# A change to a kernel

A Trainium2 kernel in raw Bass for eight cores. Each change is traced through the code before it is run; then its result is given, and at the end why.

## The inputs

From the reference program:

~~~python
kernel_name = 'mk_recurrent_d2_jaxref_r8_6f845b'
~~~

The reference program's inputs, by name, type and shape, before any split over the cores:

~~~text
L0_attn_x: float32 [4, 512, 256]
L0_attn_Wq: float32 [256, 256]
L0_attn_Wk: float32 [256, 256]
L0_attn_Wv: float32 [256, 256]
L0_attn_Wo: float32 [256, 256]
L0_attn_bo: float32 [256]
L0_ffn_gate_W_packed: int32 [2048, 128]
L0_ffn_gate_scales: float32 [2048, 8]
L0_ffn_up_W_packed: int32 [2048, 128]
L0_ffn_up_scales: float32 [2048, 8]
L0_ffn_down_W_packed: int32 [256, 1024]
L0_ffn_down_scales: float32 [256, 64]
L1_attn_w_q: float32 [256, 2048]
L1_attn_b_q: float32 [2048]
L1_attn_w_k: float32 [256, 2048]
L1_attn_b_k: float32 [2048]
L1_attn_w_v: float32 [256, 2048]
L1_attn_b_v: float32 [2048]
L1_attn_w_o: float32 [2048, 256]
L1_attn_b_o: float32 [256]
L1_ffn_gate_w: float32 [16, 256]
L1_ffn_expert_bias: float32 [16]
L1_ffn_w1: float32 [16, 256, 176]
L1_ffn_w2: float32 [16, 176, 256]
L1_ffn_w3: float32 [16, 256, 176]
L1_ffn_sw1: float32 [256, 352]
L1_ffn_sw2: float32 [352, 256]
L1_ffn_sw3: float32 [256, 352]
~~~

## The kernel

This version passes the check below. Parts that the changes do not touch are left out, as marked.

~~~python
from contextlib import ExitStack
import concourse.bass as bass
import numpy as np
from concourse import mybir
F32 = mybir.dt.float32
F16 = mybir.dt.float16
BF16 = mybir.dt.bfloat16
I32 = mybir.dt.int32
U16 = mybir.dt.uint16
U8 = mybir.dt.uint8
FP8 = mybir.dt.float8e3
ALU = mybir.AluOpType
ACT = mybir.ActivationFunctionType
AX = mybir.AxisListType
P = 128
B, T, D = 4, 512, 256
CORES = 8
SHARERS = CORES // B
NT = T // P
OWN = T // SHARERS
# ... lines 21 to 23 left out
H1, HD1 = 16, 128
# ... lines 25 to 50 left out
        self.sem, self.n = sem, 0
# ... lines 52 to 68 left out
class LayerNorm:
    def __init__(self, nc, ctx, tag, x, xT, ident, eps_tile, banks, interleaved, xn, parts):
        sb = lambda n, s, d: ctx.enter_context(nc.sbuf_tensor(f"{n}_{tag}", s, d))
        sem = lambda n: ctx.enter_context(nc.semaphore(f"{n}_{tag}"))
# ... lines 73 to 110 left out
    def vector_shift(self, dve, j):
# ... lines 112 to 115 left out
        dve.scalar_tensor_tensor(out=self.shift[:, pair], in0=self.mv[:, pair, 0], scalar=-1.0, in1=self.rstd[:, pair],
                                 op0=ALU.mult, op1=ALU.mult).then_inc(self.shift_done, 1)
    def normalise(self, eng, j):
        for t in (2 * j, 2 * j + 1):
            eng.tensor_scalar(self.xn[:, j, t % 2, :], self.x[:, t, :], self.mv[:, t, 0:1], self.rstd[:, t:t + 1],
                              ALU.subtract, ALU.mult).then_inc(self.xn_ready[j], 1)
    def high(self, dve, j):
        dve.wait_ge(self.xn_ready[j], 2)
        dve.tensor_copy(self.parts[:, j, 0], self.as_parts(j)).then_inc(self.hi_ready[j], 2)
    def low(self, eng, j):
        eng.wait_ge(self.xn_ready[j], 2)
        eng.wait_ge(self.hi_ready[j], 2)
        eng.tensor_tensor(self.parts[:, j, 1], self.as_parts(j), self.parts[:, j, 0],
                          ALU.subtract).then_inc(self.lo_ready[j], 1)
# ... lines 130 to 146 left out
def network(nc, A):
    ctx = ExitStack()
    with ctx:
        sb = lambda name, shape, dt, c=ctx: c.enter_context(nc.sbuf_tensor("s_" + name, shape, dt))
# ... lines 151 to 158 left out
        psum = [ctx.enter_context(nc.psum_tensor(f"bank{i}", [P, 512], F32)) for i in range(8)]
# ... lines 160 to 171 left out
STAGE = 1024
# ... lines 173 to 178 left out
        sb = lambda n, s, d: ctx.enter_context(nc.sbuf_tensor("fp4_" + n, s, d))
# ... lines 180 to 185 left out
def layer0(nc, A, x, xT, mine, ident, ident_b, zeros, eps_tile, fp4, wqk1, wv1, bqkv, psum):
    SC = HD0 ** -0.5
    with ExitStack() as c:
        sb = lambda n, s, d, cc=c: cc.enter_context(nc.sbuf_tensor("b0_" + n, s, d))
        sem = lambda n: c.enter_context(nc.semaphore("b0_" + n))
# ... lines 191 to 207 left out
        gsq, ga, gt, gb = (g4[:, i, :] for i in range(4))
        et, eb = g4[:, 0:2, :], g4[:, 2:4, :]
        gp = sb("gp", [P, T], F32)
        idle = sb("idle", [P, 1], F32)
        shift_rows = sb("shift_rows", [P, 2], F32)
        hT = sb("hT", [P, 2, 2, T], F16)
        early = ExitStack()
        qst = ex[:, :, :].rearrange("p a w -> p (a w)")[:, 0:DC * 3 * D].rearrange("p (c n) -> p c n", c=DC)
        ost = gp[:, :].rearrange("p (c n) -> p c n", c=DC)
        bost = stage[0:1, 0, 0:D]
        raw = sb("raw", [P, 2, 4, T], F16, early)
        pick = sb("pick", [P, 2, 2, P // HD0, 4, HD0], F16, early)
        xn = hT[:, :, :, :].rearrange("p a b t -> p (a b t)").bitcast(F32).rearrange("p (j t d) -> p j t d", j=2, d=D)
        xn_parts = sb("xn_parts", [P, 2, 2, 2, DC, P], F16, early)
        ln = LayerNorm(nc, early, "ln0", x, xT, ident, eps_tile, psum[4:6], True, xn, xn_parts)
        early.close()
# ... lines 224 to 230 left out
        ln1 = LayerNorm(nc, c, "ln1", x, xT, ident, eps_tile, psum[4:6], False, xn1, parts1)
# ... lines 232 to 234 left out
        X, O, GB, UB, FB = psum[0:3], psum[3], psum[4], psum[5], psum[6:8]
        TURN = O[:, :].bitcast(F16)
        def nm_bank(g):
            return TURN if g else FB[1][:, :].bitcast(F16)
# ... lines 239 to 252 left out
        st_mm, exp_done, p_hi, p_lo, av_mm, o_read, o_done = (
            sem(n) for n in ("st_mm", "exp_done", "p_hi", "p_lo", "av_mm", "o_read", "o_done"))
        o_lo, ot_mm, ot_done, wo_mm = (sem(n) for n in ("o_lo", "ot_mm", "ot_done", "wo_mm"))
        g_mm, u_mm, sq_r, ga_r, gt_r, gb_r, gp_r, h_hi, h_lo, d_mm = (
            sem(n) for n in ("g_mm", "u_mm", "sq", "ga", "gt", "gb", "gp", "h_hi", "h_lo", "d_mm"))
# ... lines 258 to 260 left out
        O_, GB_, UB_, FB0_, FB1_ = psum[3:8]
# ... lines 262 to 264 left out
        UNITS = [(m, half) for half in range(2) for m in range(3)]
        pieces = [("wqk", m) for m in range(2 * DC)] + [("wv", m) for m in range(DC)]
        PIECES_FROM = 12
        def piece_parts(i):
            w, m = pieces[i]
            cols = slice(0, STAGE)
            return (wqk1[:, m, 0, cols], wqk1[:, m, 1, cols]) if w == "wqk" else (wv1[:, 0, m, cols], wv1[:, 1, m, cols])
# ... lines 272 to 278 left out
        def w_target(u, nib):
            m, half = UNITS[u]
            cols = slice(half * HALF0, (half + 1) * HALF0)
            if m < 2:
                return wffn[m][:, 0, nib, cols], wffn[m][:, 1, nib, cols]
            v = wdown[:, :, :, :].rearrange("p a (j n) d -> p a n j d", n=2)
            j = slice(half * NCH0 // 4, (half + 1) * NCH0 // 4)
            return v[:, 0, nib, j, :], v[:, 1, nib, j, :]
        def unit_weights(eng, u, nib):
            m, half = UNITS[u]
            cols = slice(half * HALF0, (half + 1) * HALF0)
# ... lines 290 to 292 left out
            for a, target in enumerate(w_target(u, nib)):
                eng.tensor_tensor(target, shaped(fp4.code[:, nib, :].bitcast(F16)), shaped(fp4.scales[a][m][:, cols]),
                                  ALU.mult).then_inc(w_done, 1)
# ... lines 296 to 300 left out
        def hidden_lo(eng, s):
            eng.wait_ge(gp_r, s + 1)
            eng.wait_ge(h_hi, s + 1)
            eng.tensor_tensor(hT[:, s % 2, 1, :], gp[:, :], hT[:, s % 2, 0, :], ALU.subtract).then_inc(h_lo, 1)
        def add_to_x(eng, i):
            eng.wait_ge(e_q, i + 1)
            xv = x[:, 2 * i:2 * i + 2, :].rearrange("p t d -> p (t d)")
            eng.tensor_tensor(xv, xv, eb[:, i, :], ALU.add).then_inc(x_done[i], 1)
        def probs_hi(eng, h):
# ... lines 310 to 312 left out
            if h < P_HI_ON_ACT:
                ins = eng.activation(pT[:, h % 2, 0, :], ex[:, h % 2, :], ACT.Copy)
# ... lines 315 to 325 left out
        with nc.Block() as block:
            @block.sync
            def _(sp):
# ... lines 329 to 331 left out
                def load_codes(u):
                    m, half = UNITS[u]
                    cols = slice(half * HALF0, (half + 1) * HALF0)
                    if u >= LOADS:
                        sp.wait_ge(codes_loaded[u % LOADS], 16 * (u // LOADS))
                    sp.dma_start(fp4.codes[m][:, cols], A[f"codes{m}"][:, cols]).then_inc(codes_loaded[u % LOADS], 16)
                def spread_scales(u):
                    m, half = UNITS[u]
                    cols = slice(half * HALF0, (half + 1) * HALF0)
                    if u >= LOADS:
                        sp.wait_ge(scales_loaded[u % LOADS], 32 * (u // LOADS))
                    for a in range(2):
                        src = rows[a][m][:, cols].rearrange("g (r n) -> g r n", r=1).broadcast_to([GROUPS, SPREAD, HALF0])
                        sp.dma_start(fp4.scales[a][m][:, cols], src).then_inc(scales_loaded[u % LOADS], 16)
# ... lines 346 to 349 left out
                def stack(i):
# ... lines 351 to 353 left out
                    for par in range(2):
                        sp.dma_start((qs, ks)[i][64 * par:64 * par + STACK, 4:8, :],
                                     scr[i].rearrange("(m par) r t -> par r m t", par=2)[par]).then_inc(stacked, 16)
                def maxima_in(g):
                    sp.wait_ge(nmT_done, g + 1)
                    for par in range(2):
                        r = 64 * par + STACK
                        sp.dma_start(qs[r:r + 2, 2 * g:2 * g + 2, :].rearrange("a m (t q) -> a (m t) q", q=P),
                                     nmT[16 * par:16 * par + 16, g, :]).then_inc(nm_rows[g], 16)
# ... lines 363 to 405 left out
            def _(pool):
# ... lines 407 to 430 left out
                for i, (cols, loaded, count) in enumerate(((slice(0, 2 * D), qk_loaded, 16), (slice(2 * D, 3 * D), vo_loaded, 16))):
                    pool.wait_ge(loaded, count)
                    pool.wait_ge(qkvo_hi, i + 1)
                    pool.tensor_tensor(wqkv[:, 1, :, cols], qst[:, :, cols], wqkv[:, 0, :, cols],
# ... lines 435 to 439 left out
                for s in range(STEPS):
# ... lines 441 to 444 left out
                    if 0 <= h < H0:
                        pool.wait_ge(p_hi, h + 1)
                        pool.wait_ge(exp_done, 3 * h + 3)
                        pool.tensor_tensor(pT[:, h % 2, 1, :], ex[:, h % 2, :], pT[:, h % 2, 0, :],
                                           ALU.subtract).then_inc(p_lo, 1)
                add_to_x(pool, 0)
                ln1.low(pool, 0)
            @block.tensor
            def _(pe):
# ... lines 454 to 506 left out
                def weighted(h):
                    pe.wait_ge(p_lo, h + 1)
# ... lines 509 to 524 left out
                def hidden(m, s):
# ... lines 526 to 528 left out
                    if s:
                        pe.wait_ge((gb_r, gp_r)[m], s)
# ... lines 531 to 535 left out
                def down(s, tiles):
                    if s % 8 == 0:
                        pe.wait_ge(w_done, 4 * ((s // 8) * 3 + 3))
                    pe.wait_ge(h_lo, s + 1)
                    for t in tiles:
                        mm = split_product(pe, FB[t // 2][:, (t % 2) * D:(t % 2 + 1) * D],
                                           [[hT[:, s % 2, a, tile_cols(t)] for a in range(2)]],
                                           [[wdown[:, a, s, :] for a in range(2)]], False, False)
                    mm.then_inc(d_mm, 1)
# ... lines 545 to 552 left out
                for j in range(2):
                    fill(FB[0], START_FILL[j])
                    ln.tensor(pe, j)
                fill(FB[0], START_FILL[2])
# ... lines 557 to 596 left out
                for s in range(STEPS):
# ... lines 598 to 608 left out
                    if s == 1:
                        pe.wait_ge(tile_on_act, 6)
                        pe.wait_ge(nmT_done, 1)
                        for f2 in range(2):
                            pe.matmul(FB[f2][:, :], zeros[:, :], xT[:, 0, 0, :], start=True, stop=False, skip_group_check=True)
# ... lines 614 to 624 left out
                    if s == STEPS - 1:
# ... lines 626 to 645 left out
                        pe.wait_ge(gp_r, NCH0)
# ... lines 647 to 650 left out
                        for a in range(2):
                            for c2 in range(DC):
                                for j in range(2):
                                    for k in range(SHARERS):
                                        pe.matmul(FB[a][:, c2 * OWN + j * P:c2 * OWN + (j + 1) * P], parts1[:, j, a, k, c2, :],
# ... lines 656 to 659 left out
            def _(act):
                def maxima_out(g):
                    act.wait_ge(nm_mm, g + 1)
                    act.activation(nmT[:, g, :], nm_bank(g)[0:32, 0:P], ACT.Copy).then_inc(nmT_done, 1)
                def piece_hi(i):
                    act.wait_ge(a_loaded[i % 2], 16 * (i // 2 + 1))
                    act.activation(piece_parts(i)[0], stage[:, i % 2, :], ACT.Copy).then_inc(a_hi, 1)
                def unit_pack(u):
                    m, half = UNITS[u]
# ... lines 669 to 671 left out
                    act.activation(fp4.packed[:, u % 2, :],
                                   fp4.codes[m][:, half * HALF0:(half + 1) * HALF0].bitcast(U8)[:, 0:4 * HALF0:4],
                                   ACT.Copy).then_inc(pack_done, 1)
# ... lines 675 to 681 left out
                act.activation(fp4.each[:, :, :], fp4.each[:, :, :], ACT.Copy, scale=CODE_SCALE).then_inc(each_split[0], 1)
                act.wait_ge(each_split[0], 1)
                act.activation(fp4.each_hi[:, :, :], fp4.each[:, :, :], ACT.Copy).then_inc(each_split[0], 1)
                act.wait_ge(qk_loaded, 16)
                act.activation(wqkv[:, 0, :, 0:2 * D], qst[:, :, 0:2 * D], ACT.Copy).then_inc(qkvo_hi, 1)
# ... lines 687 to 689 left out
                act.activation(wqkv[:, 0, :, 2 * D:3 * D], qst[:, :, 2 * D:3 * D], ACT.Copy).then_inc(qkvo_hi, 1)
                def projected_hi(i):
                    kind, n, bank = QKV[i]
                    act.wait_ge(qkv_mm, i + 1)
                    if kind == "chunk":
                        ins = act.activation(raw[:, 0, n, :], bank[:, :], ACT.Copy, scale=SC if n < 2 else 1.0)
                    else:
                        ins = act.activation(vs[:, 2 * n:2 * n + 2, :, 0:HD0],
                                             bank[:, :].rearrange("p (t h d) -> p t h d", t=2, d=HD0), ACT.Copy)
                    ins.then_inc(qkv_hi, 1)
                def tile_out(i):
# ... lines 701 to 704 left out
                    else:
                        ins = act.activation(qs[:, row, :], TILE_BANKS[i][:, :], ACT.Copy)
# ... lines 707 to 716 left out
                act.activation(wo[:, 0, :, :], ost, ACT.Copy).then_inc(qkvo_hi, 1)
                projected_hi(5)
                act.activation(bo[:, 0, :], bost, ACT.Copy).then_inc(qkvo_hi, 1)
# ... lines 720 to 723 left out
                for k in range(SHARERS):
                    act.activation(own[:, k, :], ident[:, :], ACT.Copy, scale=mine[:, k:k + 1]).then_inc(qkvo_hi, 1)
                for s in range(STEPS):
                    h = s - 1
                    if 0 <= h < H0:
                        if h >= 2:
                            act.wait_ge(p_lo, h - 1)
# ... lines 731 to 734 left out
                    if 0 <= f - 1:
                        act.wait_ge(gp_r, f)
                        if f - 1 >= 2:
                            act.wait_ge(d_mm, f - 2)
                        act.activation(hT[:, (f - 1) % 2, 0, :], gp[:, :], ACT.Copy).then_inc(h_hi, 1)
# ... lines 740 to 746 left out
                    if s == TURN_STEP:
                        act.wait_ge(ot_mm, 1)
                        act.activation(oT[:, 0, :, :].rearrange("p a t -> p (a t)"), TURN, ACT.Copy).then_inc(ot_done, 1)
# ... lines 750 to 758 left out
                    if 0 <= f < NCH0:
                        act.wait_ge(ga_r, f + 1)
                        if f:
                            act.wait_ge(gb_r, f)
                        act.activation(gt, ga, ACT.Tanh, scale=GELU_K * GELU_C).then_inc(gt_r, 1)
                    if s == STEPS - 1:
                        act.wait_ge(ot_mm, 2)
                        act.activation(oT[:, 1, :, :].rearrange("p a t -> p (a t)"), TURN, ACT.Copy).then_inc(ot_done, 1)
                for i in range(2):
                    act.wait_ge(d_mm, NCH0 + i)
                    act.activation(et[:, i, :], FB[i][:, :], ACT.Tanh, scale=0.5).then_inc(e_t, 1)
# ... lines 770 to 777 left out
            def _(dve):
# ... lines 779 to 789 left out
                def maxima(h):
                    g, par, m = h // 4, h % 2, h % 4 // 2
                    for b in range(3):
                        dve.wait_ge(m_mm, 3 * h + b + 1)
                        for i in BANKROWS[b]:
                            col = ROWPLACE[i][1]
                            w = (i + 1) * P
                            ins = dve.tensor_tensor_reduce(out=masked[:, b * T + col:b * T + col + w], in0=X[b][:, col:col + w],
                                                           in1=causal[:, T - w:T], scale=-1.0, scalar=-MASKED,
                                                           op0=ALU.add, op1=ALU.min,
                                                           accum_out=nm[:, g, par, m, i:i + 1])
                        ins.then_inc(max_done, 1)
                    if h % 4 == 3:
# ... lines 803 to 805 left out
                        done(dve.tensor_scalar(parts[:, :, 0, :], flat, 1.0 / SHIFT, None, ALU.mult))
                        done.wait(dve)
                        dve.scalar_tensor_tensor(out=parts[:, :, 1, :], in0=flat, scalar=1.0 / SHIFT, in1=parts[:, :, 0, :],
                                                 op0=ALU.mult, op1=ALU.subtract).then_inc(nmp_done, 1)
# ... lines 810 to 819 left out
                def output_end(hp):
                    done.wait(dve)
                    dve.tensor_tensor(osum[:, :, :, :], osum[:, :, :, :], o4[:, :, :, VLO:VCOL], ALU.add).then_inc(o_read, 1)
                    dve.wait_ge(o_read, hp + 1)
                    rec = orec[:, :, :].rearrange("p t (h a) -> p t h a", a=1).broadcast_to([P, NT, 2, HD0])
                    dve.tensor_tensor(o[:, :, 2 * hp * HD0:2 * (hp + 1) * HD0].rearrange("p t (h d) -> p t h d", d=HD0),
                                      osum[:, :, :, :], rec, ALU.mult).then_inc(o_done, 1)
                def output_parts(cc):
# ... lines 828 to 830 left out
                    half = o[:, :, cc * P:(cc + 1) * P]
                    done(dve.tensor_copy(oparts[:, 0], half))
                    done.wait(dve)
                    dve.tensor_tensor(oparts[:, 1], half, oparts[:, 0], ALU.subtract).then_inc(o_lo, 1)
                dve.wait_ge(made, 8)
                dve.tensor_reduce(out=shift_rows[:, 0:1], in_=ident[:, :].rearrange("p (b r) -> p b r", b=2)[:, :, STACK:P // 2],
                                  op=ALU.add, axis=AX.XY).then_inc(shift_made, 1)
                dve.wait_ge(shift_made, 1)
                dve.tensor_scalar(shift_rows[:, 1:2], shift_rows[:, 0:1], SHIFT, None, ALU.mult).then_inc(shift_made, 1)
# ... lines 840 to 845 left out
                ln.low(dve, 0)
                ln.high(dve, 1)
                ln.low(dve, 1)
                ln.copy_out(dve, 1)
                def projected_lo(i):
                    kind, n, bank = QKV[i]
                    dve.wait_ge(qkv_hi, i + 1)
                    if kind == "chunk":
                        ins = dve.scalar_tensor_tensor(out=raw[:, 1, n, :], in0=bank[:, :], scalar=SC if n < 2 else 1.0,
                                                       in1=raw[:, 0, n, :], op0=ALU.mult, op1=ALU.subtract)
# ... lines 856 to 871 left out
                for s in range(STEPS):
# ... lines 873 to 878 left out
                    if 0 <= f < NCH0:
# ... lines 880 to 882 left out
                        dve.scalar_tensor_tensor(out=ga, in0=gsq, scalar=1.0 / GELU_C, in1=GB[:, :],
                                                 op0=ALU.add, op1=ALU.mult).then_inc(ga_r, 1)
# ... lines 885 to 892 left out
                    if 0 <= f < NCH0:
                        dve.wait_ge(gt_r, f + 1)
                        if f:
                            dve.wait_ge(gp_r, f)
                        dve.scalar_tensor_tensor(out=gb, in0=gt, scalar=1.0, in1=GB[:, :],
                                                 op0=ALU.add, op1=ALU.mult).then_inc(gb_r, 1)
                        dve.wait_ge(u_mm, f + 1)
                        dve.wait_ge(gb_r, f + 1)
                        if f:
                            dve.wait_ge(h_lo, f)
                        else:
                            dve.wait_ge(qkvo_lo, 3)
                        dve.scalar_tensor_tensor(out=gp[:, :], in0=gb, scalar=0.5, in1=UB[:, :],
                                                 op0=ALU.mult, op1=ALU.mult).then_inc(gp_r, 1)
# ... lines 907 to 927 left out
                def twice_silu(i):
                    dve.wait_ge(e_t, i + 1)
                    dve.wait_ge(gp_r, NCH0)
                    done(dve.scalar_tensor_tensor(out=eb[:, i, :], in0=et[:, i, :], scalar=1.0, in1=FB[i][:, :],
                                                  op0=ALU.add, op1=ALU.mult))
                def gated(i):
                    dve.wait_ge(wo_mm, i + 1)
                    done.wait(dve)
                    dve.scalar_tensor_tensor(out=eb[:, i, :], in0=X[i][:, :], scalar=0.5, in1=eb[:, i, :],
                                             op0=ALU.mult, op1=ALU.mult).then_inc(e_q, 1)
# ... lines 938 to 951 left out
                ln1.low(dve, 1)
# ... lines 953 to 957 left out
class Experts:
    def __init__(self, nc, sb):
        self.w13 = [sb(f"w13_{m}", [P, 2, DC, HID1], F16) for m in range(2)]
        self.w2 = sb("w2", [P, 2, NCH1, D], F16)
        self.sel = sb("sel", [P, HID1], F16)
        self.share = sb("share", [P, OWN], F16)
class Pieces:
    def __init__(self, nc, ctx, A, wqk, wv, wo, experts):
        sem = lambda n: ctx.enter_context(nc.semaphore(n))
        self.A, self.wqk, self.wv, self.wo, self.experts = A, wqk, wv, wo, experts
        self.stage = ctx.enter_context(nc.sbuf_tensor("s_stage_pieces", [P, 2, PIECE1], F32))
        self.loaded = [sem(f"piece_loaded{i}") for i in range(2)]
        self.hi_done, self.lo_done = sem("piece_hi"), sem("piece_lo")
        w13 = [[("w13", m, cc, half) for m in range(2) for cc in range(DC)] for half in range(2)]
        w2 = [("w2", k) for k in range(len(W2ROWS))]
# ... lines 973 to 979 stand in the diff
        kind, k = self.order[i][0:2]
        A, full = self.A, self.stage[:, i % 2, :]
        if kind in ("wqk", "wv"):
            n = H1 * HD1 // 2
            src, full = A["wqk1" if kind == "wqk" else "wv1"][k * P:(k + 1) * P, n:2 * n], full[:, 0:n]
            hi, lo = ((self.wqk[:, k, a, n:2 * n] for a in range(2)) if kind == "wqk" else
                      (self.wv[:, a, k, n:2 * n] for a in range(2)))
        elif kind == "wo":
            src, full = A["wo1"][k * 4 * P:(k + 1) * 4 * P, :].rearrange("(h p) d -> p h d", p=P), full[:, 0:4 * D]
            hi, lo = (self.wo[:, a, 4 * k:4 * k + 4, :].rearrange("p h d -> p (h d)") for a in range(2))
        elif kind == "w13":
            cc, half = self.order[i][2:]
            cols = slice(half * PIECE1, (half + 1) * PIECE1)
            src = A[f"w{k}"][cc * P:(cc + 1) * P, cols]
            hi, lo = (self.experts.w13[k][:, a, cc, cols] for a in range(2))
# ... lines 995 to 1006 left out
    def high(self, act, i):
        act.wait_ge(self.loaded[i % 2], 16 * (i // 2 + 1))
        _, full, hi, _ = self.place(i)
        act.activation(hi, full, ACT.Copy).then_inc(self.hi_done, 1)
    def low(self, eng, i):
        eng.wait_ge(self.loaded[i % 2], 16 * (i // 2 + 1))
        eng.wait_ge(self.hi_done, i + 1)
        if i:
            eng.wait_ge(self.lo_done, i)
        _, full, hi, lo = self.place(i)
        eng.tensor_tensor(lo, full, hi, ALU.subtract).then_inc(self.lo_done, 1)
PAIRS = [list(range(n, min(n + 2, NCH1))) for n in range(0, NCH1, 2)]
PAIRS_AHEAD = (2, 2)
def expert_hidden(pe, experts, xo, psum, m, n):
    bank = psum[(0, 4)[m] + n % 2]
    for u, ch in enumerate(PAIRS[n]):
        mm = split_product(pe, bank[:, u * OWN:(u + 1) * OWN],
# ... lines 1024 to 1026 left out
def attention1(nc, A, xT, xo, mine, ident, ident_b, zeros, wqk, wv, wo, bqkv, experts, pieces, psum):
    SC = HD1 ** -0.5
    NI = H1
    KEYS = [BLOCK * (j + 1) for j in range(NO)]
    FILLS = (1, 0)
# ... lines 1032 to 1034 left out
    with ExitStack() as c:
        sb = lambda n, s, d: c.enter_context(nc.sbuf_tensor("a_" + n, s, d))
        sem = lambda n: c.enter_context(nc.semaphore("a_" + n))
        bq, bk, bv = bqkv
        bo = sb("bo", [1, 2, D], F16)
        qq = sb("qq", [P, 2, 2, OWN], F16)
# ... lines 1041 to 1048 left out
        at = sb("at", [P, 2, 2, OWN], F16)
        sees = [sb(f"sees{r}", [P, BLOCK], BF16) for r in range(SHARERS)]
        unseen = sb("unseen", [P, 2, BLOCK], BF16)
        SB, JB, AO, FB = psum[0:2], psum[4:6], psum[6], psum[7]
        VB = lambda n: psum[3] if n else AO
        KB = lambda n: psum[2] if n == 1 else JB[0]
        RB = psum[2]
        LOGITS, TURN = RB[:, OWN:OWN + NO * E], RB[:, 0:OWN].bitcast(F16)
# ... lines 1057 to 1059 left out
        SCORES = RB[:, OWN + NO * E:OWN + 2 * NO * E]
        score, biased_s, masked = (
            RB[:, OWN + k * NO * E:OWN + (k + 1) * NO * E].rearrange("p (t e) -> p t e", t=NO) for k in (1, 2, 3))
        gmax, grank = (RB[:, OWN + 4 * NO * E + k * NO * G:OWN + 4 * NO * E + (k + 1) * NO * G].rearrange(
            "p (t g) -> p t g", t=NO) for k in range(2))
        col = OWN + 4 * NO * E + 2 * NO * G
# ... lines 1066 to 1074 left out
        p_mm, p_hi, p_lo = ([sem(f"{n}_{e}") for n in "qkv"] for e in ("mm", "hi", "lo"))
        s_mm, biased, exp_done = sem("s_mm"), sem("bias_ready"), sem("exp_done")
        pn_hi, pn_lo = sem("pn_hi"), sem("pn_lo")
        p_turned = [sem(f"p_turned{par}") for par in range(2)]
# ... lines 1079 to 1085 left out
        def pieces_at(n):
            return [n + 2] if 0 <= n + 2 < pieces.early else []
        with nc.Block() as block:
            @block.gpsimd
            def _(pool):
# ... lines 1091 to 1112 left out
                for n in range(-2, NI):
                    if n + 2 < NI:
                        probs_lo(n + 2)
                    for i in pieces_at(n):
                        pieces.low(pool, i)
            @block.sync
            def _(sp):
# ... lines 1120 to 1128 left out
                for i in range(pieces.early + 2):
                    if 0 <= i - 2 < NI:
# ... lines 1131 to 1136 left out
                for par in range(2):
                    sp.wait_ge(p_turned[par], 16 * NI // 2)
            @block.tensor
            def _(pe):
                def project(h, j, bank):
                    if h == H1 // 2:
                        pe.wait_ge(pieces.lo_done, pieces.count("wqk", 1) if j < 2 else pieces.count("wv", 1))
                    if j < 2:
                        src, w = ((xo, OWN), (xT, T))[j]
                        mm = split_product(pe, bank[:, 0:w],
                                           [[wqk[:, j * DC + c2, a, h * P:(h + 1) * P] for a in range(2)] for c2 in range(DC)],
                                           [[src[:, a, c2, :] for a in range(2)] for c2 in range(DC)], True, True)
                    else:
                        for t in range(NT):
                            mm = split_product(pe, bank[:, t * P:(t + 1) * P],
                                               [[xT[:, a, c2, t * P:(t + 1) * P] for a in range(2)] for c2 in range(DC)],
                                               [[wv[:, a, c2, h * P:(h + 1) * P] for a in range(2)] for c2 in range(DC)],
                                               True, True)
                    mm.then_inc(p_mm[j], 1)
                def scores(n, f):
                    par, i = n % 2, FILLS[f]
# ... lines 1158 to 1160 left out
                    if f == 0:
                        pe.wait_ge(p_lo[0], n + 1)
                        pe.wait_ge(p_lo[1], n + 1)
                    split_product(pe, SB[f][:, 0:w], [[qq[:, par, a, i * P:(i + 1) * P] for a in range(2)]],
                                  [[kk[:, par, a, 0:w] for a in range(2)]], True, True).then_inc(s_mm, 1)
                def weighted(n):
                    par = n % 2
                    if n:
                        pe.wait_ge(ao_lo, n)
                    pe.wait_ge(p_lo[2], n + 1)
                    pe.wait_ge(p_turned[par], 16 * (n // 2 + 1))
                    for kb in range(NT):
                        if kb < NO:
                            rhs = [pt[:, par, a, kb:kb + 2 * NO - 1:NO, :] for a in range(2)]
                            out = AO[:, 0:OWN].rearrange("p (i q) -> p i q", i=NO)
                        else:
                            rhs = [pt[:, par, a, NO + kb, :] for a in range(2)]
                            out = AO[:, OWN - P:OWN]
                        mm = split_product(pe, out, [[vv[:, par, a, kb * P:(kb + 1) * P] for a in range(2)]],
                                           [rhs], kb == 0, kb == NT - 1)
                    mm.then_inc(av_mm, 1)
                def out_product(n):
# ... lines 1183 to 1185 left out
                    if n == 0:
                        pe.wait_ge(g_lo, 2)
                        pe.wait_ge(made, 9)
                        whole_bank_bias(pe, FB, experts.share[0:1, 0:P], bo)
                    for t in range(NO):
                        mm = split_product(pe, FB[:, t * D:(t + 1) * D],
# ... lines 1192 to 1194 left out
                for n in range(-3, NI + 1):
                    if n + 3 < NI and n != -2:
                        if n + 3 >= 2:
                            pe.wait_ge(p_lo[1], n + 3 if n > -1 else 1)
                        project(n + 3, 1, KB(n + 3))
# ... lines 1200 to 1211 left out
                    if n == -1:
                        project(0, 2, VB(0))
                    if n == -3:
                        pe.wait_ge(own_done, 2)
                    if 0 <= n + 2 < NI:
                        scores(n + 2, 0)
                        scores(n + 2, 1)
                    if n + 3 < NI:
                        if n + 3:
                            pe.wait_ge(p_lo[0], n + 3)
                        project(n + 3, 0, JB[1])
                    if n == -3:
                        project(1, 1, KB(1))
                    if n == NI - 3:
                        pe.wait_ge(pieces.lo_done, pieces.count("w13", 1, DC - 1, 0))
                        pe.wait_ge(p_lo[1], NI)
                        expert_hidden(pe, experts, xo, psum, 1, 0)
                    if n == NI - 2:
                        pe.wait_ge(p_lo[0], NI)
                        expert_hidden(pe, experts, xo, psum, 1, 1)
                    if n == NI - 1:
                        pe.wait_ge(biased, 2 * NI)
# ... lines 1234 to 1242 stand in the diff
                        out_product(n - 1)
            @block.scalar
            def _(act):
                def high(n, j):
                    act.wait_ge(p_mm[j], n + 1)
                    if j < 2:
                        dst, w = ((qq, OWN), (kk, T))[j]
                        if n >= 2:
                            act.wait_ge(s_mm, 2 * n - 2)
                        act.activation(dst[:, n % 2, 0, :], (JB[1], KB(n))[j][:, 0:w], ACT.Identity,
                                       bias=(bq, bk)[j][:, n:n + 1]).then_inc(p_hi[j], 1)
                    else:
                        if n >= 2:
                            act.wait_ge(av_mm, n - 1)
                        act.activation(vv[:, n % 2, 0, :], VB(n)[:, :], ACT.Copy).then_inc(p_hi[j], 1)
# ... lines 1258 to 1265 left out
                for n in range(-3, NI):
                    if n + 3 < NI:
                        high(n + 3, 1)
# ... lines 1269 to 1275 left out
                    if n + 3 < NI:
                        high(n + 3, 0)
                    if n == -2:
                        act.wait_ge(g_loaded, 32)
                        act.activation(wg[:, 0], wg32[:, :, :], ACT.Copy).then_inc(g_hi, 1)
                        act.activation(bo[:, 0, :], bost, ACT.Copy).then_inc(g_hi, 1)
                    if 0 < n + 2 < NI:
                        softmax_exp(n + 2, 0)
                        softmax_exp(n + 2, 1)
                    if 0 <= n < NI:
                        act.wait_ge(av_mm, n + 1)
# ... lines 1287 to 1294 stand in the diff
            def _(dve):
                step = Count(chain)
                def do(ins):
                    step(ins)
                    step.wait(dve)
                def copy_own_xn():
                    for a in range(2):
                        dve.tensor_copy(xo[:, a].rearrange("p c t -> p (c t)"), psum[6 + a][:, :]).then_inc(own_done, 1)
                def mask():
                    dve.wait_ge(made, 4)
                    do(dve.tensor_scalar(unseen[:, 0], sees[0][:, :], 0.0, None, ALU.mult))
                    do(dve.tensor_scalar(unseen[:, 1], sees[0][:, :], mine[:, 0:1], None, ALU.mult))
                    dve.scalar_tensor_tensor(out=unseen[:, 1], in0=sees[1][:, :], scalar=mine[:, 1:2], in1=unseen[:, 1],
                                             op0=ALU.mult, op1=ALU.add).then_inc(mask_done, 1)
                def low(n, j):
                    dve.wait_ge(p_hi[j], n + 1)
                    if j < 2:
                        dst, w = ((qq, OWN), (kk, T))[j]
                        dve.scalar_tensor_tensor(out=dst[:, n % 2, 1, :], in0=(JB[1], KB(n))[j][:, 0:w],
                                                 scalar=(bq, bk)[j][:, n:n + 1], in1=dst[:, n % 2, 0, :],
                                                 op0=ALU.add, op1=ALU.subtract).then_inc(p_lo[j], 1)
                    else:
                        dve.tensor_tensor(vv[:, n % 2, 1, :], VB(n)[:, :], vv[:, n % 2, 0, :],
                                          ALU.subtract).then_inc(p_lo[j], 1)
                def maxima(n, f):
# ... lines 1320 to 1327 left out
                    dve.tensor_tensor_reduce(out=ex[:, n % 2, PCOL[i]:PCOL[i] + w], in0=SB[f][:, 0:w],
                                             in1=unseen.rearrange("p a k -> p (a k)")[:, 2 * BLOCK - w:2 * BLOCK],
                                             scale=-SC, scalar=-MASKED, op0=ALU.add, op1=ALU.min,
                                             accum_out=nbias[:, n % 2, i:i + 1]).then_inc(biased, 1)
                def probs(n):
# ... lines 1333 to 1336 left out
                    for i in FILLS:
                        s = slice(PCOL[i], PCOL[i] + KEYS[i])
                        do(dve.tensor_scalar(ex[:, n % 2, s], ex[:, n % 2, s], rinv[:, n % 2, i:i + 1], None, ALU.mult))
                        dve.tensor_copy(pn[:, n % 2, 0, s], ex[:, n % 2, s]).then_inc(pn_hi, 1)
                def output_lo(n):
                    dve.wait_ge(ao_hi, n + 1)
                    dve.scalar_tensor_tensor(out=at[:, n % 2, 1, :], in0=AO[:, 0:OWN], scalar=bv[:, n:n + 1],
                                             in1=at[:, n % 2, 0, :], op0=ALU.add, op1=ALU.subtract).then_inc(ao_lo, 1)
                by_group = lambda ap: ap.rearrange("p t (g e) -> p t g e", g=G)
                sel_e = gsel[:, :, :].rearrange("p t (g a) -> p t g a", a=1).broadcast_to([P, NO, G, EG])
                def ties(value, copy, n, lower, eq):
# ... lines 1348 to 1351 left out
                    do(dve.tensor_tensor(eq, eq, low_, ALU.mult))
                def ranks(value, copy, n, cmp_, eq, rank):
# ... lines 1354 to 1356 left out
                    do(dve.tensor_tensor(eq, cmp_[:, :, :, :], eq, ALU.add))
                    do(dve.tensor_reduce(rank, eq, axis=AX.X, op=ALU.add))
                def expert_ranks(k):
                    low_ = lower_e[:, :, :]
                    for t in range(NO):
# ... lines 1362 to 1365 left out
                        if k == (0, 3)[t]:
                            do(dve.tensor_tensor(eeq, eeq, low_, ALU.mult))
                        if k == (1, 3)[t]:
                            do(dve.tensor_tensor(ecmp[:, :, :], other, mine_, ALU.is_gt))
                        if k == (1, 4)[t]:
                            do(dve.tensor_tensor(eeq, ecmp[:, :, :], eeq, ALU.add))
                        if k == (2, 4)[t]:
                            do(dve.tensor_reduce(rank[:, t, :], eeq, axis=AX.X, op=ALU.add))
                def route(part):
                    if part == 0:
# ... lines 1376 to 1378 left out
                        do(dve.tensor_scalar(score[:, :, :], score[:, :, :], 1.0, 0.5, ALU.add, ALU.mult))
                        bias_t = bias[:, :].rearrange("p (a e) -> p a e", a=1).broadcast_to([P, NO, E])
                        do(dve.tensor_tensor(biased_s[:, :, :], score[:, :, :], bias_t, ALU.add))
# ... lines 1382 to 1387 left out
                    if part == 3:
                        do(dve.tensor_scalar(gsel[:, :, :], grank[:, :, :], TOPK_G - 0.5, None, ALU.is_lt))
                        do(dve.tensor_tensor(by_group(masked[:, :, :]), by_group(biased_s[:, :, :]), sel_e, ALU.mult))
                        do(dve.tensor_scalar(gsel[:, :, :], grank[:, :, :], TOPK_G - 0.5, MASKED, ALU.is_ge, ALU.mult))
                    if part == 4:
                        do(dve.tensor_tensor(by_group(masked[:, :, :]), by_group(masked[:, :, :]), sel_e, ALU.add))
# ... lines 1394 to 1396 left out
                    if part == 10:
                        do(dve.tensor_scalar(rank[:, :, :], rank[:, :, :], TOPK - 0.5, None, ALU.is_lt))
                        do(dve.tensor_tensor(score[:, :, :], score[:, :, :], rank[:, :, :], ALU.mult))
                        do(dve.tensor_reduce(total[:, :], score[:, :, :], axis=AX.X, op=ALU.add))
                        do(dve.reciprocal(total[:, :], total[:, :]))
                    if part == 11:
                        tot = total[:, :].rearrange("p (t a) -> p t a", a=1).broadcast_to([P, NO, E])
                        do(dve.tensor_tensor(score[:, :, :], score[:, :, :], tot, ALU.mult))
# ... lines 1405 to 1409 left out
                for n in range(-3, NI):
                    if n + 3 < NI:
                        low(n + 3, 1)
                    if n == -3:
                        low(0, 0)
                        mask()
                    if n == SHARE_STEP:
                        dve.wait_ge(s_turned, 1)
                        dve.wait_ge(made, 10)
                        dve.tensor_copy(experts.share[0:SHARE_ROWS - 1, :], TURN[0:SHARE_ROWS - 1, 0:OWN]).then_inc(s_copied, 1)
                    if 0 <= n + 2 < NI:
                        maxima(n + 2, 0)
                    if n == -2:
                        maxima(0, 1)
                    if 0 < n + 3 < NI:
                        low(n + 3, 0)
                    if 0 < n + 2 < NI:
                        maxima(n + 2, 1)
                    if ROUTE_STEP <= n < ROUTE_STEP + ROUTE_PARTS:
                        route(n - ROUTE_STEP)
                    if 0 <= n + 2 < NI:
# ... lines 1431 to 1438 stand in the diff
        sb = lambda n, s, d: c.enter_context(nc.sbuf_tensor("m_" + n, s, d))
# ... lines 1440 to 1451 stand in the diff
        OWN_STEP = 9
        def pieces_at(n):
            i = pieces.early + n
            return [i] if i < len(pieces.order) else []
        def residual(eng, j):
            eng.wait_ge(e_g, j + 1)
            eng.wait_ge(x_chosen, 1)
            cols = slice(j * D, (j + 1) * D)
            eng.tensor_tensor(gt[:, 1, cols], gb[:, 1, cols], x_own[:, j, :], ALU.add).then_inc(e_x[j], 1)
        with nc.Block() as block:
            @block.sync
            def _(sp):
                for i in range(pieces.early + 2, len(pieces.order)):
                    pieces.load(sp, i)
                for j in range(NO):
                    sp.wait_ge(e_x[j], 1)
                    sp.dma_start(A["out"][j * P:(j + 1) * P, :], gt[:, 1, j * D:(j + 1) * D]).then_inc(stored, 16)
                sp.wait_ge(stored, NO * 16)
            @block.tensor
            def _(pe):
                def down(n):
                    pe.wait_ge(h_lo, n + 1)
# ... lines 1474 to 1476 left out
                    for u, ch in enumerate(PAIRS[n]):
                        for t in range(NO):
                            mm = split_product(pe, FB[:, t * D:(t + 1) * D],
                                               [[hT[:, n % 2, a, u * OWN + t * P:u * OWN + (t + 1) * P] for a in range(2)]],
                                               [[w2[:, a, ch, :] for a in range(2)]], False, False)
                    mm.then_inc(d_mm, 1)
                pe.matmul(FB[:, :], zeros[:, :], xT[:, 0, 0, :], start=True, stop=False, skip_group_check=True)
                for n in range(NP1):
                    par = n % 2
                    if PIECE1 // P in PAIRS[n]:
                        pe.wait_ge(pieces.lo_done, pieces.count("w13", 1, DC - 1, 1))
                    for m, (done, read) in enumerate(((g_mm, gb_r), (u_mm, gu_r))):
                        if n >= PAIRS_AHEAD[m]:
                            if n >= 2:
# ... lines 1491 to 1497 stand in the diff
                    mm.then_inc(c_mm, 1)
                    if n >= 2:
                        down(n - 2)
                for n in range(NP1 - 2, NP1):
                    down(n)
            @block.scalar
            def _(act):
                for n in range(NP1 + 1):
                    if n < NP1:
                        par, w = n % 2, width[n]
                        if n >= PAIRS_AHEAD[0]:
                            act.wait_ge(g_mm, n + 1 - PAIRS_AHEAD[0])
                        if n >= 2:
                            act.wait_ge(gp_r, n - 1)
                        act.activation(gt[:, par, 0:w], GB[par][:, 0:w], ACT.Tanh, scale=0.5).then_inc(gt_r, 1)
                    if n:
                        par, w = (n - 1) % 2, width[n - 1]
# ... lines 1515 to 1521 stand in the diff
                        x4 = x.rearrange("p (j s) d -> p j s d", s=SHARERS)
                        for k, part in enumerate((x_own, x_other)):
                            act.activation(part[:, :, :], x4[:, :, k, :], ACT.Copy, scale=mine[:, k:k + 1]).then_inc(x_scaled, 1)
                act.wait_ge(d_mm, NP1)
                act.activation(gt[:, 0, :], FB[:, :], ACT.Tanh, scale=0.5).then_inc(e_t, 1)
            @block.gpsimd
            def _(pool):
                for i in range(pieces.early, len(pieces.order)):
                    pieces.low(pool, i)
                pool.wait_ge(x_scaled, 2)
                pool.tensor_tensor(x_own[:, :, :], x_own[:, :, :], x_other[:, :, :], ALU.add).then_inc(x_chosen, 1)
                residual(pool, 0)
            @block.vector
# ... lines 1535 to 1541 stand in the diff
                    dve.wait_ge(gt_r, n + 1)
                    dve.scalar_tensor_tensor(out=gb[:, par, 0:w], in0=gt[:, par, 0:w], scalar=1.0, in1=GB[par][:, 0:w],
                                             op0=ALU.add, op1=ALU.mult).then_inc(gb_r, 1)
                    if n:
                        low(n - 1)
                    if n >= PAIRS_AHEAD[1]:
                        dve.wait_ge(u_mm, n + 1 - PAIRS_AHEAD[1])
                    dve.wait_ge(gb_r, n + 1)
                    dve.scalar_tensor_tensor(out=gt[:, par, 0:w], in0=gb[:, par, 0:w], scalar=0.5, in1=UB[par][:, 0:w],
# ... lines 1551 to 1568 stand in the diff
    import concourse.bacc as bacc
    from concourse.bass_utils import run_bass_kernel_spmd
    i = {k: np.asarray(v) for k, v in inputs.items()}
    def halves(w):
        return np.concatenate([w[0::2], w[1::2]], axis=0)
    def fp4(name):
        codes, scales = i[f"L0_ffn_{name}_W_packed"], i[f"L0_ffn_{name}_scales"]
        if name == "down":
            c = codes.T.reshape(8, P, D).transpose(1, 0, 2)
            s = scales.T.reshape(8, GROUPS, D).transpose(1, 0, 2)
        else:
# ... lines 1580 to 1593 left out
    for n in "qkv":
        host[f"b{n}1"] = i[f"L1_attn_b_{n}"].reshape(H1, HD1).T
# ... lines 1596 to 1619 left out
    aps["out"] = nc.dram_tensor("out_x", (OWN, D), F32, kind="ExternalOutput").ap()
# ... lines 1621 to 1624 left out
    for core in range(CORES):
        out[core // SHARERS, core % SHARERS::SHARERS] = r.results[core]["out_x"]
    return out
~~~

## The check

Each version is built for the chip and then run in the instruction-level simulator with its race detector on. The run must end, and the outputs must be finite and agree with the reference within bounds. A version can fail by a data race, a semaphore race, a deadlock, NaN or inf, wrong values, a read of memory that it has not written, or a refusal by the build. The simulator fills memory that was never written with NaN and refuses most reads of bytes that still belong to an earlier tile. The race detector takes semaphore waits and drains, with what follows from them, as order. Queue order serves between TensorE's matmuls and transposes, except in the row-tile case below; on another engine it does not order a compute instruction's write after an earlier compute instruction's read, whatever the distance. It also counts as data races, when nothing orders them, two engines on one PSUM bank and 32-partition quadrant, reads included; two matmuls from different row tiles of one tiling mode into one bank and quadrant; and two Pool instructions in which different Q7 cores both read or both write the same 16 partitions, the cores being counted from each operand's start partition. A wait on an engine's compute instruction covers its earlier compute instructions. Most reads of SBUF or PSUM bytes last written under another tensor's name are refused, padding included.

## Change 1, to the kernel above

~~~diff
--- before.py
+++ after.py
@@ -973,7 +973,7 @@
         self.order = ([("wo", 0)] + [("wqk", m) for m in (2, 3, 0, 1)] + [("wo", 1)] + [("wv", c) for c in range(DC)]
                       + [("wo", 2), ("wo", 3)] + w13[0] + w2[0:2])
         self.order += w13[1] + w2[2:]
-        self.early = H1
+        self.early = H1 + 2
     def count(self, *piece):
         return self.order.index(piece) + 1
     def place(self, i):
@@ -1234,9 +1234,10 @@
                         expert_hidden(pe, experts, xo, psum, 0, 0)
                     if 0 <= n < NI:
                         weighted(n)
-                    if 0 < n + 1 < NI:
-                        pe.wait_ge(p_lo[2], n + 1)
-                        project(n + 1, 2, VB(n + 1))
+                    if 0 < n + 2 < NI:
+                        if n + 2 >= 2:
+                            pe.wait_ge(p_lo[2], n + 2)
+                        project(n + 2, 2, VB(n + 2))
                     if 0 <= n - 1 < NI:
                         if n == NI:
                             expert_hidden(pe, experts, xo, psum, 0, 1)
@@ -1287,8 +1288,10 @@
                         if n >= 2:
                             act.wait_ge(wo_mm, n - 1)
                         act.activation(at[:, n % 2, 0, :], AO[:, 0:OWN], ACT.Identity, bias=bv[:, n:n + 1]).then_inc(ao_hi, 1)
-                    if 0 <= n + 1 < NI:
-                        high(n + 1, 2)
+                    if n == -1:
+                        high(0, 2)
+                    if 0 < n + 2 < NI:
+                        high(n + 2, 2)
                     for i in pieces_at(n):
                         pieces.high(act, i)
             @block.vector
@@ -1431,8 +1434,10 @@
                         probs(n + 2)
                     if 0 <= n < NI:
                         output_lo(n)
-                    if 0 <= n + 1 < NI:
-                        low(n + 1, 2)
+                    if n == -1:
+                        low(0, 2)
+                    if 0 < n + 2 < NI:
+                        low(n + 2, 2)
 def mixture(nc, A, x, xT, xo, x_own, mine, zeros, experts, pieces, stored, psum):
     w2, sel, share = experts.w2, experts.sel, experts.share
     with ExitStack() as c:
@@ -1440,12 +1445,13 @@
         sem = lambda n: c.enter_context(nc.semaphore("m_" + n))
         NP1 = len(PAIRS)
         width = [len(p) * OWN for p in PAIRS]
-        gt, gb, gp = (sb(n, [P, 2, 2 * OWN], F32) for n in ("gt", "gb", "gp"))
+        gt, gb = (sb(n, [P, 2, 2 * OWN], F32) for n in ("gt", "gb"))
         hT = sb("hT", [P, 2, 2, 2 * OWN], F16)
         GB, CB, UB, FB = psum[0:2], psum[2:4], psum[4:6], psum[6]
         g_mm, u_mm, c_mm, gt_r, gb_r, gu_r, gp_r, h_hi, h_lo, d_mm, e_t, e_g = (
             sem(n) for n in ("g_mm", "u_mm", "c_mm", "tanh", "gb", "gu", "gp", "h_hi", "h_lo", "d_mm", "e_tanh",
                              "e_gate"))
+        e_half, half = sem("e_half"), sb("half", [P, 2 * OWN], F32)
         e_x = [sem(f"e_x{j}") for j in range(NO)]
         x_other = sb("x_other", [P, NO, D], F32)
         x_scaled, x_chosen = sem("x_scaled"), sem("x_chosen")
@@ -1491,7 +1497,7 @@
                                 pe.wait_ge(read, n - 1)
                             expert_hidden(pe, experts, xo, psum, m, n).then_inc(done, 1)
                     if n >= 2:
-                        pe.wait_ge(gp_r, n - 1)
+                        pe.wait_ge(h_lo, n - 1)
                     for u, ch in enumerate(PAIRS[n]):
                         mm = pe.matmul(CB[par][:, u * OWN:(u + 1) * OWN], sel[:, ch * P:(ch + 1) * P], share[:, :],
                                        start=True, stop=True, skip_group_check=True)
@@ -1515,7 +1521,7 @@
                         act.wait_ge(gp_r, n)
                         if n >= 3:
                             act.wait_ge(d_mm, n - 2)
-                        act.activation(hT[:, par, 0, 0:w], gp[:, par, 0:w], ACT.Copy).then_inc(h_hi, 1)
+                        act.activation(hT[:, par, 0, 0:w], CB[par][:, 0:w], ACT.Copy).then_inc(h_hi, 1)
                     for i in pieces_at(n):
                         pieces.high(act, i)
                     if n == OWN_STEP:
@@ -1535,7 +1541,7 @@
             def _(dve):
                 def low(n):
                     dve.wait_ge(h_hi, n + 1)
-                    dve.tensor_tensor(hT[:, n % 2, 1, 0:width[n]], gp[:, n % 2, 0:width[n]], hT[:, n % 2, 0, 0:width[n]],
+                    dve.tensor_tensor(hT[:, n % 2, 1, 0:width[n]], CB[n % 2][:, 0:width[n]], hT[:, n % 2, 0, 0:width[n]],
                                       ALU.subtract).then_inc(h_lo, 1)
                 for n in range(NP1):
                     par, w = n % 2, width[n]
@@ -1551,18 +1557,19 @@
                                              op0=ALU.mult, op1=ALU.mult).then_inc(gu_r, 1)
                     dve.wait_ge(c_mm, n + 1)
                     dve.wait_ge(gu_r, n + 1)
-                    if n >= 2:
-                        dve.wait_ge(h_lo, n - 1)
-                    dve.tensor_tensor(gp[:, par, 0:w], gt[:, par, 0:w], CB[par][:, 0:w], ALU.mult).then_inc(gp_r, 1)
+                    dve.tensor_tensor(CB[par][:, 0:w], gt[:, par, 0:w], CB[par][:, 0:w], ALU.mult).then_inc(gp_r, 1)
+                    if n == OWN_STEP:
+                        dve.tensor_scalar(half[:, :], psum[7][:, :], 0.5, None, ALU.mult).then_inc(e_half, 1)
                 low(NP1 - 1)
+                dve.wait_ge(d_mm, NP1)
+                dve.wait_ge(e_half, 1)
+                dve.tensor_tensor(gb[:, 0, :], FB[:, :], half[:, :], ALU.mult).then_inc(e_half, 1)
+                dve.wait_ge(e_half, 2)
                 dve.wait_ge(e_t, 1)
-                dve.scalar_tensor_tensor(out=gb[:, 0, :], in0=gt[:, 0, :], scalar=1.0, in1=FB[:, :],
-                                         op0=ALU.add, op1=ALU.mult).then_inc(gb_r, 1)
-                dve.wait_ge(gb_r, NP1 + 1)
                 for j in range(NO):
                     cols = slice(j * D, (j + 1) * D)
-                    dve.scalar_tensor_tensor(out=gb[:, 1, cols], in0=gb[:, 0, cols], scalar=0.5, in1=psum[7][:, cols],
-                                             op0=ALU.mult, op1=ALU.mult).then_inc(e_g, 1)
+                    dve.scalar_tensor_tensor(out=gb[:, 1, cols], in0=gt[:, 0, cols], scalar=1.0, in1=gb[:, 0, cols],
+                                             op0=ALU.add, op1=ALU.mult).then_inc(e_g, 1)
                 residual(dve, NO - 1)
 _OUT = (B, T, D)
 def kernel(**inputs):
~~~

### Trace

1. The diff, hunk by hunk.
 - `self.early` goes from 16 to 18 (`H1 + 2`): the split of pieces between attention and mixture.
 - PE: the V projection of head n+2 (was n+1) into `VB`, i.e. bank 3. The `p_lo[2]` wait is skipped for head 1.
 - ACT and DVE: `high(…, 2)` and `low(…, 2)` move one head ahead, and head 0 is handled at n = -1. They touch `vv`.
 - Mixture: `gp` is dropped. New `half` is [P, 512] F32, with new semaphore `e_half`.
 - PE: before the `CB[par]` matmuls, the wait changes from `gp_r` to `h_lo`.
 - ACT hi and DVE lo read `CB` (banks 2, 3). DVE multiplies in place in `CB`, and its `h_lo` wait goes.
 - DVE: psum[7] is halved into `half` at `OWN_STEP`. The tail now reads `FB` (bank 6) before the `e_t` wait. The last products come from SBUF.

2. Pieces: does every piece still get its high and low? The order is wo0, four wqk, wo1, two wv, wo2, wo3 (10 entries), four w13 of half 0 (14), two w2 (16), then w13 of half 1. In attention, ACT runs n up to 15, so `pieces_at` reaches n+2 = 17. The Pool loop starts at -2 and also reaches 17. That makes 18 pieces, matching early = 18. Mixture takes i = 18+n on ACT and `range(18, len)` on Pool, with loads from 20. The attention sync loop runs i to 19, and `0 <= i - 2 < NI` guards its head part. Its load lines and the body of `load` are left out. Pieces 16 and 17 write half 1 of w13[0] and of its partner, while the `expert_hidden` calls in attention use chunks 0 to 3, inside half 0. No overlap arises.

3. V projection, first trips. At n = -1, PE runs `project(0, 2, VB(0))` into bank 6, then later `project(1, 2, VB(1))` into bank 3 without a wait. Does anything still read bank 3? The printed lines of attention name bank 3 only through `VB(n)` for n ≥ 1, so this is its first use there. ACT then runs high(0,2) and high(1,2), with `p_mm[2]` at 1 then 2. DVE runs low(0,2) and low(1,2). At n = 0, `weighted(0)` waits `p_lo[2]` ≥ 1, then PE waits for 2 and projects head 2.

4. Middle trip n = 6. `weighted(6)` waits `p_lo[2]` ≥ 7. Then PE waits for 8, which is low(7,2), issued at the end of DVE's n = 5. `project(8, 2)` also waits `pieces.lo_done` ≥ 8. Piece 7 is handled by ACT and Pool at n = 5, so no cycle forms. ACT high(8,2) waits `av_mm` ≥ 7, i.e. weighted(6), the last reader of `vv[:, 0]`. DVE low follows through `p_hi[2]` ≥ 9. Last trip: n = 13 makes head 15, and n = 14, 15 make none. The `vv` slots are ordered by `act.wait_ge(av_mm, n - 1)`.

5. In-place product in `CB`. Operand check: `tensor_tensor(CB[par], gt, CB[par])` has one PSUM input and an fp32 output. The low op has one PSUM input and an SBUF `hT` input. The ACT read of PSUM is legal.
 Trip n = 0: PE fills bank 2 (`c_mm` 1), DVE multiplies (`gp_r` 1), ACT at n = 1 waits `gp_r` ≥ 1 and writes `h_hi` 1, and DVE at n = 1 waits `h_hi` ≥ 1 in `low(0)` and raises `h_lo` to 1. PE at n = 2 waits `h_lo` ≥ 1 before refilling bank 2. ACT's read precedes low, so it is covered. Readers of bank 2 never overlap: the DVE low waits for ACT's hi.

6. Is DVE's removed `h_lo` wait replaced? At n = 2 DVE waits `c_mm` ≥ 3, and PE issued those matmuls after `h_lo` ≥ 1. The order low(0) → PE → `c_mm` → DVE write therefore stands. Could PE's new wait lock? low(n-2) sits in DVE's iteration n-1, which needs g_mm n and ACT's hi(n-2). hi(n-2) needs `gp_r` n-1 and `d_mm` n-3, and down(n-4) was issued in PE's iteration n-2. Nothing there depends on PE's iteration n.

7. The halving at `OWN_STEP` = 9: psum[7] is 512 fp32 columns and `half` is 2·256 = 512. The out products there are covered by `c_mm` ≥ 10, since a wait on a PE matmul covers PE's earlier matmuls. The write of `half` is its first. The trip exists only if NP1 ≥ 10. NP1's constants are left out, so this cannot be settled: with fewer trips `e_half` would stay 0 and DVE would stop. No printed line shows that.

8. The tail on DVE:
 `dve.wait_ge(d_mm, NP1)`, `dve.wait_ge(e_half, 1)`, `dve.tensor_tensor(gb[:, 0, :], FB[:, :], half[:, :], ALU.mult)`.
 The tail on ACT:
 `act.wait_ge(d_mm, NP1)`, `act.activation(gt[:, 0, :], FB[:, :], ACT.Tanh, scale=0.5).then_inc(e_t, 1)`.
 In both blocks `FB` is psum[6], all 128 partitions. Both engines are released by the same `d_mm` = NP1. Does something else order them? `e_half` 1 is raised by DVE itself. `dve.wait_ge(e_t, 1)` now stands after the read of `FB`, whereas it used to stand before the only DVE read. ACT waits on nothing from DVE after its last hi. So the ACT read and the DVE read of bank 6 are unordered in both directions. The Trainium skill, in its PSUM page, states that two engines on one bank and quadrant collide, ScalarE read with VectorE read included, and that colliding reads return wrong data. The check counts this as a data race.

9. Remaining tail. `gb[:, 0]` is rewritten after its old readers: the gu products lead to `gp_r`, to hi, to down and so to `d_mm`. The last loop waits `e_half` ≥ 2 and `e_t` ≥ 1 before reading `gb[:, 0]` and `gt[:, 0]`. It writes `gb[:, 1]`, and residual waits `e_g`. The arithmetic (tanh+1)·(FB·0.5·psum7) equals the old one.

10. Weighing. The early V projection and the in-place `CB` work both close, through `av_mm` and `h_lo`. The trip count for `OWN_STEP` stays unseen and only a small NP1 would make it a hang. The shared bank 6 read at the end is unordered on every schedule, and both reads are released by the same increment. The forecast is a data race: a PSUM bank conflict between ACT's Tanh and DVE's multiply on `FB`.

Verdict before the run: it fails with a data race (chance of passing: 4 in 100).

### Result

The version failed with a data race.

~~~text
PsumBankConflict: PSUM bank conflict (core 0): DVE READ(bank6) and the earlier Activation READ(bank6) both use PSUM bank 6, partitions 0-31, and nothing orders them: the earlier instruction is Activation instruction #318 and engine DVE is only synchronized with Activation instructions through #317.
Prior Instruction I-5485 : ACT Activation wait:S[m_d_mm]>=13 out=[dt.float32@m_gt_set:[[1024, 128], [1, 512]]] in=[dt.float32@bank6_set:[[512, 128], [1, 512]], 0, 0.5, 0] func=ActivationFunctionType.Tanh  update:S[m_e_tanh]++1
Current Instruction I-5646 : DVE TensorTensor wait:S[m_e_half]>=1 out=[dt.float32@m_gb_set:[[1024, 128], [1, 512]]] in=[dt.float32@bank6_set:[[512, 128], [1, 512]], dt.float32@m_half_set:[[512, 128], [1, 512]]] op=AluOpType.mult  update:S[m_e_half]++1
~~~

## Trying a fix

Step 8 of the trace already found this fault. DVE's TensorTensor I-5646, held only by `m_e_half` >= 1, and ACT's Tanh I-5485, released by `m_d_mm` >= 13, both read bank 6. DVE is synchronized with ACT only through #317, while the Tanh is #318, because the `e_t` wait stands after the multiply.

~~~diff
--- before.py
+++ after.py
@@ -1564,7 +1564,7 @@
                 dve.wait_ge(d_mm, NP1)
                 dve.wait_ge(e_half, 1)
+                dve.wait_ge(e_t, 1)
                 dve.tensor_tensor(gb[:, 0, :], FB[:, :], half[:, :], ALU.mult).then_inc(e_half, 1)
                 dve.wait_ge(e_half, 2)
-                dve.wait_ge(e_t, 1)
                 for j in range(NO):
                     cols = slice(j * D, (j + 1) * D)
~~~

With `e_t` >= 1 ahead of the multiply, the Tanh has finished with bank 6 before DVE reads it. The Tanh waits only for `d_mm`, which needs DVE's last `low` and not the multiply, so no cycle arises. The 13 in the message gives NP1 = 13, so the halving at `OWN_STEP` = 9 does run. What may remain is a fault behind the first, in the last loop or in `residual`, whose operands keep their waits. Chance of passing: 88 in 100.

The patched version passed the check.

The run confirms that waiting for `e_t` before the multiply orders the two reads of bank 6, and it met no second fault; the patched version was not run on a chip. The patch cures the fault. It gives up only the overlap of Tanh with the multiply. "held only by `m_e_half` >= 1" is false: `dve.wait_ge(d_mm, NP1)` also stands before the multiply, but it does not cover the Tanh.

## Why change 1 failed

The rule, from the check and the Trainium skill's PSUM page, is that two engines may not use one PSUM bank and quadrant unordered, reads included. Before the change, `dve.wait_ge(e_t, 1)` stood in front of DVE's only tail read of `FB`. The page measured ScalarE-read with VectorE-read on trn2: status 1004 and mostly wrong data. A chip would be harmed when the reads overlap, which the shared release invites (not run).

The trace in hindsight. Step 8 decided it.

Step 2 misnames a target. `w13[1]` begins with `("w13", 0, 0, 1)` and `("w13", 0, 1, 1)`, so pieces 16 and 17 both write half 1 of `experts.w13[0]`, rows `cc` 0 and 1, and none of `experts.w13[1]`. Its conclusion of no overlap stands.

Step 6 is false in one count. It says low(n-2)'s iteration n-1 "needs g_mm n". ACT waits `n + 1 - PAIRS_AHEAD[0]`, which for iteration n-1 is n-2, and there is no such wait while n-1 is below 2. Its conclusion of no lock stands.

Step 7 left NP1 open because its constants are not printed. The message's `m_d_mm>=13` gives NP1 = 13, so trip 9 exists and the feared hang does not. The patched version keeps `e_half` and its halving, and its run ended. The pass also supports the conclusions of steps 2 to 6, since the earlier V projection, the 18 early pieces and the `CB` reuse remain in it.

To carry over. When a DVE read of a PSUM bank is moved ahead of a wait on ACT, check whether ACT also reads or writes that bank in the same quadrant and whether anything else orders the two; read against read still needs an order.
